# Rescheduling of the next batch's normalisation coefficients, the final batch's query preparation and the tail of the last attention block

A Trainium2 kernel in raw Bass, reviewed for correctness before it was run.

## The reference

~~~python
import numpy as np
import jax
import jax.numpy as jnp
def _softmax(x, axis=-1):
    return jax.nn.softmax(x, axis=axis)
def _gelu(x):
    return jax.nn.gelu(x, approximate=True)
def _silu(x):
    return jax.nn.silu(x)
def _sigmoid(x):
    return jax.nn.sigmoid(x)
def _layernorm(x, axis=-1, eps=1e-5):
    m = jnp.mean(x, axis=axis, keepdims=True)
    v = jnp.var(x, axis=axis, keepdims=True)
    return (x - m) / jnp.sqrt(v + eps)
def _scatter_add(tgt, idx, src, axis=0):
    return tgt.at[idx].add(src)
def _segment_sum(src, seg, n):
    return jax.ops.segment_sum(src, seg, n)
kernel_name = 'mk_conv_seq_d1_conv_nchw512_e7a863'
def setup_inputs(seed: int = 0):
    np.random.seed(seed)
    _w = jnp.asarray
    def _rec_inputs():
        import jax
        import jax.numpy as jnp
        _gk = jax.random.key(seed)
        x = -0.0001732 + 1 * jax.random.normal(jax.random.fold_in(_gk, 1), (4, 512, 48, 48), jnp.float32)
        return x
    x = _rec_inputs()
    def _L0_conv_setup():
        import jax, jax.numpy as jnp
        import numpy as np
        import math
        C = 512
        N_HEADS = 8
        N_GROUPS = 32
        EPS = 1e-05
        key = jax.random.key(seed)
        k1, k2, k3 = jax.random.split(key, 3)
        B, H, W = (4, 48, 48)
        x = jax.random.normal(k1, (B, C, H, W), dtype=jnp.float32)
        gn_w = jnp.ones((C,), jnp.float32)
        gn_b = jnp.zeros((C,), jnp.float32)
        qkv_w = jax.random.normal(k2, (3 * C, C), jnp.float32) * (1.0 / math.sqrt(C))
        qkv_b = jnp.zeros((3 * C,), jnp.float32)
        proj_w = jax.random.normal(k3, (C, C), jnp.float32) * (1.0 / math.sqrt(C))
        proj_b = jnp.zeros((C,), jnp.float32)
        return {'x': x, 'gn_w': gn_w, 'gn_b': gn_b, 'qkv_w': qkv_w, 'qkv_b': qkv_b, 'proj_w': proj_w, 'proj_b': proj_b}
    _L0_conv_all = _L0_conv_setup()
    _L0_conv_in = {k: v for k, v in _L0_conv_all.items() if k in ('gn_w', 'gn_b', 'qkv_w', 'qkv_b', 'proj_w', 'proj_b', )}
    del _L0_conv_all
    return {
        "x": x,
        "L0_conv_gn_w": _L0_conv_in["gn_w"],
        "L0_conv_gn_b": _L0_conv_in["gn_b"],
        "L0_conv_qkv_w": _L0_conv_in["qkv_w"],
        "L0_conv_qkv_b": _L0_conv_in["qkv_b"],
        "L0_conv_proj_w": _L0_conv_in["proj_w"],
        "L0_conv_proj_b": _L0_conv_in["proj_b"],
    }
def reference(x, L0_conv_gn_w, L0_conv_gn_b, L0_conv_qkv_w, L0_conv_qkv_b, L0_conv_proj_w, L0_conv_proj_b):
    import jax
    import jax.numpy as jnp
    def _L0_conv_ref(x, gn_w, gn_b, qkv_w, qkv_b, proj_w, proj_b):
        import jax, jax.numpy as jnp
        import numpy as np
        import math
        C = 512
        N_HEADS = 8
        N_GROUPS = 32
        EPS = 1e-05
        b, c, h, w = x.shape
        T = h * w
        xf = x.reshape(b, c, T)
        xg = xf.reshape(b, N_GROUPS, c // N_GROUPS, T)
        mean = xg.mean(axis=(2, 3), keepdims=True)
        var = xg.var(axis=(2, 3), keepdims=True)
        xn = (xg - mean) * jax.lax.rsqrt(var + EPS)
        xn = xn.reshape(b, c, T) * gn_w[None, :, None] + gn_b[None, :, None]
        qkv = jnp.einsum('oc,bct->bot', qkv_w, xn) + qkv_b[None, :, None]
        ch = c // N_HEADS
        qkv = qkv.reshape(b * N_HEADS, 3 * ch, T)
        q, k, v = jnp.split(qkv, 3, axis=1)
        scale = 1.0 / math.sqrt(math.sqrt(ch))
        weight = jnp.einsum('bct,bcs->bts', q * scale, k * scale)
        weight = jax.nn.softmax(weight.astype(jnp.float32), axis=-1).astype(qkv.dtype)
        a = jnp.einsum('bts,bcs->bct', weight, v).reshape(b, c, T)
        hout = jnp.einsum('oc,bct->bot', proj_w, a) + proj_b[None, :, None]
        return (xn + hout).reshape(b, c, h, w)
    def _gn(v, G=32, eps=1e-5):
        B_, C_, H_, W_ = v.shape
        g = v.reshape(B_, G, C_ // G, H_, W_)
        m = jnp.mean(g, axis=(2, 3, 4), keepdims=True)
        s = jnp.var(g, axis=(2, 3, 4), keepdims=True)
        return ((g - m) / jnp.sqrt(s + eps)).reshape(v.shape)
    def _ln_c(v, eps=1e-6):
        m = jnp.mean(v, axis=1, keepdims=True)
        s = jnp.var(v, axis=1, keepdims=True)
        return (v - m) / jnp.sqrt(s + eps)
    def _ln_t(v, eps=1e-5):
        m = jnp.mean(v, axis=-1, keepdims=True)
        s = jnp.var(v, axis=-1, keepdims=True)
        return (v - m) / jnp.sqrt(s + eps)
    def _to_tokens(v):
        B_, C_, H_, W_ = v.shape
        return v.reshape(B_, C_, H_ * W_).transpose(0, 2, 1)
    def _from_tokens(t, like):
        B_, C_, H_, W_ = like.shape
        return t.transpose(0, 2, 1).reshape(B_, C_, H_, W_)
    x = _L0_conv_ref(x, L0_conv_gn_w, L0_conv_gn_b, L0_conv_qkv_w, L0_conv_qkv_b, L0_conv_proj_w, L0_conv_proj_b)
    return x
_drawn_inputs = setup_inputs
def setup_inputs(seed=0):
    import zlib
    import numpy as np
    out = dict(_drawn_inputs(seed))
    spreads = {'L0_conv_gn_w': (1.0, 0.2),
     'L0_conv_gn_b': (0.0, 0.1),
     'L0_conv_qkv_b': (0.0, 0.1),
     'L0_conv_proj_b': (0.0, 0.1)}
    factors = {}
    for name, (base, spread) in spreads.items():
        noise = np.random.default_rng([zlib.crc32(name.encode()), seed]).standard_normal(out[name].shape)
        drawn = base * np.exp(spread * noise) if base else spread * noise
        out[name] = jnp.asarray(drawn.astype(out[name].dtype))
    for name, factor in factors.items():
        out[name] = (out[name] * factor).astype(out[name].dtype)
    return out
~~~

## The kernel before

This version passed the check below.

Parts that the change does not touch are left out, as marked.

~~~python
import concourse.bass as bass
from concourse import mybir
from contextlib import ExitStack
def attention_block_program(nc, x, gn_w, gn_b, wqkv_t, bqk, bv, wproj_t, bproj, att, out):
    fp32 = mybir.dt.float32
    fp32r = mybir.dt.float32r
    ALU = mybir.AluOpType
    ACT = mybir.ActivationFunctionType
    AX = mybir.AxisListType
    B, C, T = x.shape
    H = 8
    D = C // H
    CT = C // 128
    GROUP = C // 32
    EPS = 1e-5
    SCALE = float(D) ** -0.5
    PAIRS = H // 2
    N = 384
    CH = T // N
    QT = N // 128
    KT = T // 128
    STEPS = KT * CH
    BSTEPS = PAIRS * STEPS
    GS = 2
    SLOTS = STEPS // GS
    BLOCKS = PAIRS * CH
    BLOCK_SLOTS = KT // GS
    ADDS = KT - 1
    VG = KT // 3
    RING = 8
    PRIMED = 1
    PJ = CH * CT
    XPARTS = 3
    XW = T // XPARTS
    XITEMS = CT * XPARTS
    PIECES = 4
    FIN_AFTER = 2
    AHEAD = KT + 6
    UNIT_KEYS = (256, 512)
    EARLY_Q = 2
    PROBS_PRIMED = AHEAD + 1
    INNER, LAST = range(2)
    PARTS = 4
    SPREAD = (((0, 0, 2), (1, 2, 4)), ((3, 0, 1), (4, 1, 2), (5, 2, 4)), ((6, 0, 1), (7, 1, 2), (8, 2, 4)))
    LAST_OWN_Q = (((0, 0, 2), (1, 2, 4)), ((3, 0, 2), (4, 2, 4)), ((5, 0, 2), (6, 2, 4)), ((7, 0, 2), (8, 2, 4)))
    LAST_RUNS = ((13, (1, 1, 2)), (16, (1, 1, 1, 1)),
                 *((r + d, n) for r in (21, 30, 39) for d, n in ((0, (1, 1, 2)), (3, (1, 1, 2)), (6, (2, 2)))),
                 *((r, (2, 2)) for r in (48, 50, 52)))
    STATS_AT, STATS_EVERY = 44, 2
    MEAN_SLOT, VAR_SLOT, COEF_SLOT = 38, 47, 49
    NORM_AT, NORM_EVERY = 18, 2
    COEF_AT = (PAIRS - 2) * SLOTS + COEF_SLOT
    SPLIT_AT = 43
    def kind_of(p):
        return LAST if p == PAIRS - 1 else INNER
    def batch_plan(more_batches):
        before, after = ([[] for _ in range(PAIRS * SLOTS)] for _ in range(2))
        def whole(at, s, key):
            at[s].append((key, 0, PARTS))
        for p in range(PAIRS):
            s0, kind = p * SLOTS, kind_of(p)
            own_q = [("q", p, c) for c in range(EARLY_Q, CH)]
            next_k = [("k", p + 1, c) for c in range(CH)]
            next_q = [("q", p + 1, c) for c in range(EARLY_Q)]
            next_v = [("v", p + 1, g) for g in range(VG)]
            if kind == INNER:
                for n, key in enumerate(own_q + next_k + next_q + next_v):
                    for s, a, b in SPREAD[n % 3]:
                        before[s0 + n // 3 * BLOCK_SLOTS + s].append((key, a, b))
            else:
                for key, parts in zip(own_q, LAST_OWN_Q):
                    for s, a, b in parts:
                        before[s0 + s].append((key, a, b))
                if more_batches:
                    for key, (s, parts) in zip(next_k + next_q + next_v, LAST_RUNS):
                        done = 0
                        for n in parts:
                            before[s0 + s].append((key, done, done + n))
                            s, done = s + 1, done + n
            if p == PAIRS - 2 and more_batches:
                whole(before, s0 + MEAN_SLOT, ("groupmean", PAIRS, 0))
                whole(before, s0 + VAR_SLOT, ("groupvar", PAIRS, 0))
            for j in range(CH):
                if (p, j) != (PAIRS - 1, CH - 1):
                    whole(after, s0 + BLOCK_SLOTS * (j + 1) + FIN_AFTER, ("finish", p, j))
        return before, after
    def completed(items):
        return [key for key, _, b in items if b == PARTS]
    PLANS = [batch_plan(True), batch_plan(False)]
    TAIL = ("finish", PAIRS - 1, CH - 1)
    def stream_uses(plan):
        before, after = plan
        keys = [k for i in range(PAIRS * SLOTS) for k in completed(before[i] + after[i])] + [TAIL]
        return {k: n for n, k in enumerate(keys)}
    USES = [stream_uses(plan) for plan in PLANS]
    def prep_numbers(keys):
        return {k: n for n, k in enumerate(k for k in keys if k[0] in "qk")}
    PREPS = [prep_numbers(uses) for uses in USES]
    FIRST_BANKS = 5
# ... lines 100 to 110 left out
    FIRST = first_order()
    FIRST_USES = {k: (n % FIRST_BANKS, n // FIRST_BANKS)
                  for n, k in enumerate(k for k in FIRST if k[0] != "aux")}
    FIRST_PREPS = prep_numbers(FIRST_USES)
    FIRST_UNITS = [k for k in FIRST if k[0] == "aux"]
    def first_count(bank):
        return sum(1 for k, _ in FIRST_USES.values() if k == bank)
    def use(b, last, key):
        return 0, first_count(0) + len(USES[0]) * b + USES[last][key]
    def prep_number(b, last, key):
# ... lines 121 to 126 left out
    neg_rows = nc.dram_tensor("neg_rows", (2 * QT, 128), fp32, kind="Internal").ap()
# ... lines 128 to 133 left out
    with ExitStack() as ctx:
        def sb(name, shape, dt=fp32):
            return ctx.enter_context(nc.sbuf_tensor(name, shape, dt))
        def sem(name):
            return ctx.enter_context(nc.semaphore(name))
# ... lines 139 to 199 left out
        scores = ctx.enter_context(nc.psum_tensor("scores", [128, 2, 2, 512], fp32))
        oacc = ctx.enter_context(nc.psum_tensor("oacc", [128, 512], fp32))
        aux_banks = ctx.enter_context(nc.psum_tensor("aux_banks", [128, 2, 512], fp32))
        pool_bank = ctx.enter_context(nc.psum_tensor("pool_bank", [128, 512], fp32))
# ... lines 204 to 250 left out
        proj_full = sem("proj_full")
        proj_saved = sem("proj_saved")
        out_ready = sem("out_ready")
        stored = [sem(f"stored{i}") for i in range(2)]
        block = ctx.enter_context(nc.Block())
        def first_batch(k):
            return k == 0
        def wait_full(engine, u):
            engine.wait_ge(bank_full[u[0]], u[1] + 1)
        def wait_free(engine, u):
            engine.wait_ge(bank_free[u[0]], u[1] + 1)
        def units_done(b, s):
            return AHEAD + BSTEPS * b + s + 1
        def fin_steps(j):
            t = GS * (BLOCK_SLOTS * (j + 1) + FIN_AFTER) + GS
            return [t + i for i in range(PIECES)]
        def pieces_at():
            at = {}
            for p in range(PAIRS):
                for j in range(CH):
                    if (p, j) != (PAIRS - 1, CH - 1):
                        for i, t in enumerate(fin_steps(j)):
                            at.setdefault(p * STEPS + t, []).append((p * CH + j, i))
            return at
        PIECES_AT = pieces_at()
        def put_at():
            return {p * STEPS + fin_steps(j)[-1]: p * CH + j for p in range(PAIRS) for j in range(CH)
                    if (p, j) != (PAIRS - 1, CH - 1)}
        PUT_AT = put_at()
        LAST_S0 = (PAIRS - 1) * STEPS
        STATS_S0 = (PAIRS - 2) * STEPS
        STATS_STEPS = {STATS_S0 + STATS_AT + STATS_EVERY * n: n for n in range(XITEMS)}
        NORM_STEPS = {LAST_S0 + NORM_AT + NORM_EVERY * n: n for n in range(XITEMS)}
        @block.sync
        def _(sp):
# ... lines 286 to 289 left out
            def load_x(b, m):
                if m < XITEMS:
                    i, part = m // XPARTS, m % XPARTS
                else:
                    part, i = (m - XITEMS) // CT, (m - XITEMS) % CT
                buf = m % XPARTS
                sp.dma_start(xtile[:, buf, :], x[bass.ds(b, 1), i * 128:(i + 1) * 128, part * XW:(part + 1) * XW]
                             .rearrange("b c t -> (b c) t")).then_inc(x_in[buf], 16)
            def send_max(n, blk):
# ... lines 299 to 308 left out
            def put_block(b, blk):
                p, j = blk // CH, blk % CH
                sp.wait_ge(o_normed, PRIMED + BLOCKS * b + blk + 1)
                sp.dma_start(att[p, :, chunk(j)], o_norm[:, :]).then_inc(att_out, 16)
            def stream(b, last):
                before, _ = PLANS[last]
                nb = b + 1
                for s in range(BSTEPS):
# ... lines 317 to 334 left out
                    if s in PUT_AT:
                        blk = PUT_AT[s]
                        put_block(b, blk)
                        if blk == BLOCKS - 4:
                            sp.wait_ge(xn_ready, XITEMS * (b + 1 if last else b + 2))
                            sp.wait_ge(att_out, PRIMED + 16 * (BLOCKS * b + blk + 1))
                            load_att(b, 0)
                            load_att(b, 1)
                        elif blk == BLOCKS - 2:
                            sp.wait_ge(att_out, PRIMED + 16 * (BLOCKS * b + blk + 1))
                            load_next_att(b, 0)
                    if s % GS < GS - 1:
                        continue
                    for key in completed(before[s // GS]):
                        if key == ("q", p, CH - 1) and not (last and p == PAIRS - 1):
                            wait_full(sp, use(b, last, key))
                            load_weights(wq, (p + 1) % PAIRS, 0, wq_in)
                        elif key == ("k", p + 1, CH - 1) and not (last and p >= PAIRS - 2):
                            wait_full(sp, use(b, last, key))
                            load_weights(wk, (p + 2) % PAIRS, D, wk_in)
                        elif key == ("v", p + 1, VG - 1) and not (last and p >= PAIRS - 2):
                            wait_full(sp, use(b, last, key))
                            load_weights(wv, (p + 2) % PAIRS, 2 * D, wv_in)
            def load_att(b, tc):
# ... lines 359 to 361 left out
                sp.wait_ge(att_lo_ready, CT * (CH * b + tc + 1))
                load_att(b, tc + 2)
            def chan(ap, b, tc):
                return ap[bass.ds(b, 1), :, chunk(tc)].rearrange("b (k c) t -> c (b k) t", c=128)
            def projection(b):
                sp.wait_ge(pv_done, PRIMED + BSTEPS * (b + 1))
                sp.wait_ge(added, PRIMED + ADDS * BLOCKS * (b + 1))
                for tc in range(2):
                    sp.dma_start(xres(tc), chan(x, b, tc)).then_inc(xres_in[tc], 16)
                for tc in range(CH):
                    i = tc % 2
                    if tc == 2:
                        sp.wait_ge(att_out, PRIMED + 16 * BLOCKS * (b + 1))
                    if tc + 3 < CH:
                        load_next_att(b, tc + 1)
                    if tc == 0:
                        put_block(b, BLOCKS - 1)
                    sp.wait_ge(out_ready, PRIMED + PJ * b + CT * (tc + 1))
                    sp.dma_start(chan(out, b, tc), xres(i)).then_inc(stored[i], 16)
                    if tc + 2 < CH:
                        sp.wait_ge(stored[i], PRIMED + 16 * (CH // 2 * b + tc // 2 + 1))
                        sp.dma_start(xres(i), chan(x, b, tc + 2)).then_inc(xres_in[i], 16)
            for s in (att_out, stored[0], stored[1]):
                sp.sem_inc(s, PRIMED)
            for i in range(CT):
                sp.dma_start(xn[:, i, :], x[0, i * 128:(i + 1) * 128, :]).then_inc(x0_in[i], 16)
            load_weights(wk, 0, D, wk_in)
            load_weights(wq, 0, 0, wq_in)
            for dst, src in ((gw, gn_w), (gb, gn_b), (pb, bproj), (bvs, bv)):
                sp.dma_start(dst, src).then_inc(consts_in, 16)
            for dst, r in ((bias_q, 0), (bias_k, D)):
# ... lines 393 to 407 left out
            for i in range(2):
                sp.wait_ge(stored[i], PRIMED + 16 * (CH // 2) * B)
            sp.wait_ge(att_out, PRIMED + 16 * BLOCKS * B)
            for par in range(2):
                sp.wait_ge(seeds_in[par], 16 * BLOCKS // 2 * B)
            for signal in (wq_in, wk_in, wv_in):
                sp.wait_ge(signal, 32 * PAIRS * B)
        @block.tensor
        def _(pe):
# ... lines 417 to 451 left out
            def group_var(k, u):
                pe.wait_ge(dev_ready, k + 1)
                filled(mm(bank_for(u)[:, 0:CT], groups[:, :], tmp, start=True, stop=True), u)
            def finish(b, blk, u):
                pe.wait_ge(added, PRIMED + ADDS * (BLOCKS * b + blk + 1))
                to = bank_for(u)
                for e in range(2):
# ... lines 459 to 478 left out
            def make_pv(s, b, last):
                p, t = s // STEPS, s % STEPS
                kt = t % KT
                if t == 0 and p > 0:
                    wait_free(pe, use(b, last, ("v", p, VG - 1)))
                pe.wait_ge(probs_ready, PROBS_PRIMED + BSTEPS * b + s + 1)
                if kt == 0:
                    pe.wait_ge(o_saved, PRIMED + BLOCKS * b + p * CH + t // KT)
                for e in range(2):
                    ins = mm(oacc[head(e), 0:N], vals[p % 2][:, kt, head(e)],
                             prob(s)[:, e * N:(e + 1) * N], start=(kt == 0), stop=(kt == KT - 1))
                ins.then_inc(pv_done, 1)
            def unit_of_step(s, b, last):
# ... lines 492 to 494 left out
                p, qt, kc = unit
                if kc == 0 and qt % QT == 0:
                    if qt == 0:
                        wait_free(pe, use(b, last, ("k", p, CH - 1)))
                    wait_free(pe, use(b, last, ("q", p, qt // QT)))
                max_unit(AHEAD + BSTEPS * b + s, p, qt, kc)
            def behind(key, since, until, b, last):
                kind, p, i = key
                u = use(b, last, key)
                pairs = PAIRS * b + p
                if kind == "q":
                    if since == 0:
                        pe.wait_ge(wq_in, 32 * (pairs + 1))
                    prep(wq, i, u, since, until)
                elif kind == "k":
                    if since == 0:
                        pe.wait_ge(wk_in, 32 * (pairs + 1))
                    if p == PAIRS and i % 2 == 0:
                        pe.wait_ge(xn_ready, XITEMS * (b + 1) + CT * (i // 2 + 1))
                    prep(wk, i, u, since, until)
                elif kind == "v":
                    if since == 0:
                        pe.wait_ge(wv_in, 32 * (pairs + 1))
                    v_group(i, u, since, until)
                elif kind == "finish":
                    finish(b, p * CH + i, u)
                elif kind == "groupmean":
                    group_mean(b + 1, u)
                else:
                    group_var(b + 1, u)
            def stream(b, last):
                before, after = PLANS[last]
                pe.wait_ge(proj_saved, PRIMED + PJ * b)
                for i in range(PAIRS * SLOTS):
                    first, second = GS * i, GS * i + 1
                    unit_of_step(first, b, last)
                    make_scores(first, b)
                    make_scores(second, b)
                    unit_of_step(second, b, last)
                    for key, since, until in before[i]:
                        behind(key, since, until, b, last)
                    if i:
                        make_pv(first - 2, b, last)
                        make_pv(first - 1, b, last)
                    for key, since, until in after[i]:
                        behind(key, since, until, b, last)
                make_pv(BSTEPS - 2, b, last)
                make_pv(BSTEPS - 1, b, last)
            def projection(b, last):
                pe.wait_ge(wproj_lo_ready, 1)
                for tc in range(CH):
                    i = tc % 2
                    if tc == 1:
                        finish(b, BLOCKS - 1, use(b, last, TAIL))
                        if not last:
                            wait_free(pe, use(b, last, ("v", PAIRS, VG - 1)))
                    for low in range(2):
                        pe.wait_ge(att_lo_ready if low else att_hi_ready, CT * (CH * b + tc + 1))
                        products = ([(wproj_hi, att_lo[i])] if low
                                    else [(wproj_hi, att_hi[i]), (wproj_lo, att_hi[i])])
                        for ot in range(CT):
                            n = tc * CT + ot
                            if not low and n >= 4:
                                pe.wait_ge(proj_saved, PRIMED + PJ * b + n - 3)
                            for w, a in products:
                                for k in range(CT):
                                    ins = mm(scores[:, n // 2 % 2, n % 2, 0:N], w[:, k, ot * 128:(ot + 1) * 128],
                                             a[:, k, :], start=(not low and w is wproj_hi and k == 0),
                                             stop=(low == 1 and k == CT - 1))
                            if low:
                                ins.then_inc(proj_full, 1)
# ... lines 566 to 568 left out
            for key in FIRST:
                kind, i, j = key
                u = FIRST_USES.get(key)
                if kind == "groupmean":
                    group_mean(0, u)
                elif kind == "groupvar":
                    group_var(0, u)
                elif kind == "bias":
                    pe.wait_ge(wproj_in, 16)
                    pe.wait_ge(consts_in, 128)
                    to = bank_for(u)
                    for ot in range(CT):
                        for k in range(CT):
                            last = mm(to[:, ot:ot + 1], wproj_full[:, k, ot * 128:(ot + 1) * 128], bvs[:, k:k + 1],
                                      start=(k == 0), stop=(k == CT - 1))
                    filled(last, u)
                elif kind in ("q", "k"):
                    pe.wait_ge(wq_in if kind == "q" else wk_in, 32)
                    pe.wait_ge(xn_ready, CT * (j // 2 + 1))
                    prep(wq if kind == "q" else wk, j, u)
# ... lines 589 to 608 left out
        def _(act):
# ... lines 610 to 617 left out
            def sqrt(u):
                wait_free(act, u)
                a(root, gvar, ACT.Sqrt).then_inc(root_ready, 1)
            def normalize(n, k):
                part, i = n // CT, n % CT
                to = xn[:, i, part * XW:(part + 1) * XW]
                tile = to
                if not first_batch(k):
                    tile = xtile[:, n % XPARTS, :]
                    act.wait_ge(x_in[n % XPARTS], 16 * (2 * CT * (k - 1) + (XITEMS + n) // XPARTS + 1))
                act.wait_ge(coefs_ready, k + 1)
                a(to, tile, ACT.Identity, scale=next_a[:, i:i + 1], bias=next_b[:, i:i + 1]).then_inc(xn_ready, 1)
            def save_o(b, blk):
                act.wait_ge(pv_done, PRIMED + BSTEPS * b + KT * (blk + 1))
                act.wait_ge(o_normed, PRIMED + BLOCKS * b + blk)
                a(o_raw[:, :], oacc[:, 0:N], ACT.Copy).then_inc(o_saved, 1)
            def att_high(b, tc, rows=slice(0, CT)):
# ... lines 635 to 638 left out
            def exponentials(s, b):
                if s == 0:
                    act.wait_ge(out_ready, PRIMED + PJ * b)
                if s == RING // 2:
                    for i in range(2):
                        act.wait_ge(stored[i], PRIMED + 16 * (CH // 2) * b)
                if s >= RING:
                    gone = s - RING
                    act.wait_ge(pv_done, PRIMED + BSTEPS * b + gone + 1)
                    act.wait_ge(added, PRIMED + ADDS * (BLOCKS * b + gone // KT) + max(1, gone % KT))
                act.wait_ge(scores_full, BSTEPS * b + s + 1)
                a(prob(s).rearrange("p (h n) -> p h n", n=N), scores[:, s % 2, :, 0:N], ACT.Exp,
                  scale=SCALE).then_inc(probs_ready, 1)
            def seed(s, b, since=None):
                blk = s // KT
                if s % KT < 2:
                    act.wait_ge(seeds_in[blk % 2], 16 * (BLOCKS // 2 * b + blk // 2 + 1))
                if s < 2:
                    act.wait_ge(banks_opened, 1)
                    act.wait_ge(proj_saved, since)
                else:
                    act.wait_ge(probs_ready, PROBS_PRIMED + BSTEPS * b + s - 1)
# ... lines 661 to 673 left out
            def stream(b, last):
                before, after = PLANS[last]
                for i in range(PAIRS * SLOTS):
# ... lines 677 to 686 left out
                    for s in range(GS * i, GS * i + GS):
                        if s in NORM_STEPS and not last:
                            if NORM_STEPS[s] == 0:
                                wait_full(act, use(b, last, ("q", PAIRS - 1, CH - 1)))
                            normalize(NORM_STEPS[s], b + 1)
                    n = i - (PAIRS - 1) * SLOTS - SPLIT_AT
# ... lines 693 to 695 left out
            def projection(b, last):
                att_high(b, 1)
                act.wait_ge(res_coefs_ready, b + 1)
                for n in range(PJ):
                    act.wait_ge(proj_full, PJ * b + n + 1)
                    if n >= 8:
                        act.wait_ge(out_ready, PRIMED + PJ * b + n - 7)
                    else:
                        act.wait_ge(added, PRIMED + ADDS * BLOCKS * (b + 1) - (RING - 1 - n // 2))
                    a(proj_sb[:, n % 8, :], scores[:, n // 2 % 2, n % 2, 0:N], ACT.Identity,
                      bias=res_b[:, n % CT:n % CT + 1]).then_inc(proj_saved, 1)
                    if n % CT == CT - 1 and n // CT + 2 < CH:
                        att_high(b, n // CT + 2)
# ... lines 709 to 740 left out
        def _(dve):
            v = nc.vector
            NORM_LINKS = 7
            def low_part(hi, lo, c, bias, u, n):
                dve.wait_ge(hi_ready, n + 1)
                v.scalar_tensor_tensor(lo[:, chunk(c)], bank(u)[:, 0:N], bias, hi[:, chunk(c)].bitcast(fp32),
                                       ALU.add, ALU.subtract).then_inc(bank_free[u[0]], 1)
            def unit_max(n, qt, kc, rows_negated):
                dve.wait_ge(aux_full, n + 1)
# ... lines 750 to 753 left out
            def negate_max(j, n, sent):
# ... lines 755 to 758 left out
                if sent is None:
                    dve.wait_ge(negated, 1)
                else:
                    dve.wait_ge(negated, sent + 1)
                    dve.wait_ge(neg_out, 64 * sent)
                v.transpose(neg_cols[:, :], neg_max[:, :]).then_inc(neg_ready, 1)
            def take_stats(n, k):
                i, part = n // XPARTS, n % XPARTS
                if first_batch(k):
                    tile = xn[:, i, part * XW:(part + 1) * XW]
                    if part == 0:
                        dve.wait_ge(x0_in[i], 16)
                else:
                    tile = xtile[:, part, :]
                    dve.wait_ge(x_in[part], 16 * (2 * CT * (k - 1) + i + 1))
                if part == 0 and (i or not first_batch(k)):
                    dve.wait_ge(stats_done, CT * k + i)
                for c in range(2):
                    last = v.bn_stats(stats[:, 2 * part + c, :], tile[:, c * N:(c + 1) * N])
                last.then_inc(stats_taken, 1)
                if part == XPARTS - 1:
                    dve.wait_ge(stats_taken, XPARTS * (CT * k + i + 1))
                    v.memset(spare[:, :], 0.0)
                    v.bn_aggr(meanvar[:, i, :], stats[:, :, :]).then_inc(stats_done, 1)
            def link(ins, n):
                ins.then_inc(chain, 1)
                dve.wait_ge(chain, n)
            def deviations(k, u):
                at = NORM_LINKS * k
                wait_full(dve, u)
                if not first_batch(k):
                    dve.wait_ge(coefs_ready, k)
                v.tensor_tensor(dev, meanvar[:, :, 0], bank(u)[:, 0:CT], ALU.subtract)
                v.tensor_copy(gmean, bank(u)[:, 0:CT]).then_inc(bank_free[u[0]], 1)
                wait_free(dve, u)
                link(v.tensor_tensor(inv, dev, dev, ALU.mult), at + 1)
                v.tensor_tensor(tmp, inv, meanvar[:, :, 1], ALU.add).then_inc(dev_ready, 1)
            def group_variance(u):
                wait_full(dve, u)
                v.tensor_scalar_add(gvar, bank(u)[:, 0:CT], EPS).then_inc(bank_free[u[0]], 1)
            def coefs(k):
                at = NORM_LINKS * k + 1
                dve.wait_ge(root_ready, k + 1)
                dve.wait_ge(dev_ready, k + 1)
                link(v.reciprocal(inv, root), at + 1)
                link(v.tensor_tensor(tmp, inv, inv, ALU.mult), at + 2)
                link(v.tensor_tensor(tmp, tmp, gvar, ALU.mult), at + 3)
                link(v.tensor_scalar(tmp, tmp, -0.5, 1.5, ALU.mult, ALU.add), at + 4)
                link(v.tensor_tensor(inv, inv, tmp, ALU.mult), at + 5)
                if not first_batch(k):
                    dve.wait_ge(res_coefs_ready, k)
                v.tensor_tensor(next_a, inv, gw, ALU.mult).then_inc(chain, 1)
                dve.wait_ge(chain, at + 6)
                v.tensor_tensor(tmp, gmean, next_a, ALU.mult).then_inc(shift_ready, 1)
                dve.wait_ge(shift_ready, k + 1)
                v.tensor_tensor(next_b, gb, tmp, ALU.subtract).then_inc(coefs_ready, 1)
            def take_recip(b, blk, u, piece):
                n = BLOCKS * b + blk
                if piece == 0:
                    wait_full(dve, u)
                    dve.wait_ge(cols_ready, PRIMED + n)
                    v.transpose(turned[:, :], bank(u)[:, 0:N]).then_inc(bank_free[u[0]], 1)
                elif piece == 1:
                    wait_free(dve, u)
                    dve.wait_ge(recip_ready, PRIMED + n)
                    v.reciprocal(recip_cols[:, :], turned[:, :].rearrange("p (c r) -> p c r", r=32)[:, :, 0])\
                        .then_inc(cols_ready, 1)
                elif piece == 2:
                    dve.wait_ge(cols_ready, PRIMED + n + 1)
                    dve.wait_ge(o_normed, PRIMED + n)
                    v.transpose(recip[:, :].rearrange("p (c r) -> p c r", r=32),
                                recip_cols[:, :].rearrange("p (c o) -> p c o", o=1)
                                .broadcast_to([128, N // 32, 32])).then_inc(recip_ready, 1)
                else:
                    dve.wait_ge(recip_ready, PRIMED + n + 1)
                    dve.wait_ge(o_saved, PRIMED + n + 1)
                    dve.wait_ge(att_out, PRIMED + 16 * n)
                    v.tensor_tensor(o_norm[:, :], o_raw[:, :], recip[:, :], ALU.mult).then_inc(o_normed, 1)
            def att_low(b, tc, rows=slice(0, CT)):
                i = tc % 2
                dve.wait_ge(att_hi_ready, CT * (CH * b + tc) + rows.stop)
                v.tensor_tensor(att_lo[i][:, rows, :], att_raw[i][:, rows, :], att_hi[i][:, rows, :].bitcast(fp32),
                                ALU.subtract).then_inc(att_lo_ready, rows.stop - rows.start)
            def unit_of_step(s, b, last):
                unit = unit_at(s, last)
# ... lines 844 to 850 left out
            def behind(key, b, last):
                kind, p, i = key
                u = use(b, last, key)
                if kind == "q":
                    low_part(q_hi, q_lo, i, pair_bias(bias_q, p), u, prep_number(b, last, key))
                elif kind == "k":
                    low_part(k_hi[p % 2], k_lo[p % 2], i, pair_bias(bias_k, p), u,
                             prep_number(b, last, key))
                elif kind == "groupmean":
                    deviations(b + 1, u)
                elif kind == "groupvar":
                    group_variance(u)
            def low_parts(items):
                return [key for key in completed(items) if key[0] in "qk"]
            def stream(b, last):
                before, _ = PLANS[last]
                for i in range(PAIRS * SLOTS + 1):
                    for s in range(GS * i, min(GS * i + GS, BSTEPS)):
                        unit_of_step(s, b, last)
                        if s % GS == 0 and i:
                            for key in low_parts(before[i - 1]):
                                behind(key, b, last)
                        for blk, piece in PIECES_AT.get(s, ()):
                            take_recip(b, blk, use(b, last, ("finish", blk // CH, blk % CH)), piece)
                        if s in STATS_STEPS and not last:
                            take_stats(STATS_STEPS[s], b + 1)
                    if i == PAIRS * SLOTS:
                        for key in low_parts(before[i - 1]):
                            behind(key, b, last)
                    else:
                        for key in completed(before[i]):
                            if key[0] not in "qk":
                                behind(key, b, last)
                    if i == COEF_AT and not last:
                        coefs(b + 1)
                    n = i - (PAIRS - 1) * SLOTS - SPLIT_AT - 1
                    if 0 <= n < CT:
                        att_low(b, 0, slice(n, n + 1))
            def projection(b, last):
                att_low(b, 1)
                for piece in range(PIECES):
                    take_recip(b, BLOCKS - 1, use(b, last, TAIL), piece)
                for n in range(PJ):
                    tc, ot = n // CT, n % CT
                    i = tc % 2
                    if ot == 0 and 0 < tc < CH - 1:
                        att_low(b, tc + 1)
                    if ot == 0:
                        dve.wait_ge(xres_in[i], 16 * (CH // 2 * b + tc // 2 + 1))
                    dve.wait_ge(proj_saved, PRIMED + PJ * b + n + 1)
                    tile = xres(i)[:, ot, :]
                    v.scalar_tensor_tensor(tile, tile, res_a[:, ot:ot + 1], proj_sb[:, n % 8, :],
                                           ALU.mult, ALU.add).then_inc(out_ready, 1)
            for s in (o_normed, out_ready, cols_ready, recip_ready):
                dve.sem_inc(s, PRIMED)
            v.memset(ones[:, :], 1.0).then_inc(consts_made, 1)
            v.memset(neg_max[:, :], 0.0).then_inc(consts_made, 1)
            for n in range(XITEMS):
                take_stats(n, 0)
            deviations(0, FIRST_USES["groupmean", 0, 0])
            group_variance(FIRST_USES["groupvar", 0, 0])
            dve.wait_ge(consts_in, 128)
            coefs(0)
            u = FIRST_USES["bias", 0, 0]
            wait_full(dve, u)
            v.tensor_tensor(pb, pb, bank(u)[:, 0:CT], ALU.add).then_inc(bank_free[u[0]], 1)
            units = 0
            for kind, i, j in FIRST:
                u = FIRST_USES.get((kind, i, j))
                if kind == "q":
                    low_part(q_hi, q_lo, j, pair_bias(bias_q, 0), u, FIRST_PREPS[kind, i, j])
                elif kind == "k":
                    low_part(k_hi[0], k_lo[0], j, pair_bias(bias_k, 0), u, FIRST_PREPS[kind, i, j])
                elif kind == "aux":
                    unit_max(units, i, j, None)
                    units += 1
                    if units == QT * CH:
                        negate_max(0, units, None)
            dve.wait_ge(wproj_hi_ready, 1)
            v.tensor_tensor(wproj_lo[:, :, :], wproj_full, wproj_hi[:, :, :].bitcast(fp32),
                            ALU.subtract).then_inc(wproj_lo_ready, 1)
            def batch(b, last):
                dve.wait_ge(coefs_ready, b + 1)
                dve.wait_ge(out_ready, PRIMED + PJ * b)
                dve.wait_ge(proj_saved, PRIMED + PJ * b)
                wait_free(dve, FIRST_USES["bias", 0, 0])
                v.tensor_copy(res_a, next_a)
                v.tensor_tensor(res_b, next_b, pb, ALU.add).then_inc(res_coefs_ready, 1)
                stream(b, last)
                projection(b, last)
# ... lines 941 to 943 left out
        def _(pool):
            gp = nc.gpsimd
            def add(s, b):
                kt, blk = s % KT, s // KT
                if kt == 0:
# ... lines 949 to 951 left out
                if kt == 1:
                    if blk >= 2:
                        pool.wait_ge(o_normed, PRIMED + BLOCKS * b + blk - 1)
                    gp.tensor_tensor(acc, prob(s - 1), prob(s), ALU.add).then_inc(added, 1)
                else:
                    pool.wait_ge(added, PRIMED + ADDS * (BLOCKS * b + blk) + kt - 1)
                    gp.tensor_tensor(acc, acc, prob(s), ALU.add).then_inc(added, 1)
            pool.sem_inc(added, PRIMED)
            gp.memset(groups[:, :], 1.0 / GROUP).then_inc(masks_filled, 1)
# ... lines 961 to 969 left out
            def batch(b):
                pool.wait_ge(o_normed, PRIMED + BLOCKS * b)
                for s in range(BSTEPS):
                    add(s, b)
            for b in range(B):
                batch(b)
def kernel(**inputs):
# ... lines 977 to 981 left out
    B, C, HH, WW = x.shape
    H, CT = 8, C // 128
    D = C // H
# ... lines 985 to 999 left out
    aps = {n: nc.dram_tensor(n, v.shape, mybir.dt.from_np(v.dtype), kind="ExternalInput").ap()
           for n, v in arrays.items()}
    att = nc.dram_tensor("att", (CT, 128, HH * WW), fp32, kind="Internal").ap()
    out = nc.dram_tensor("out", (B, C, HH * WW), fp32, kind="ExternalOutput").ap()
# ... lines 1004 to 1007 left out
~~~

## The change

The change smooths the Vector engine's load. The coefficient chain of the next batch's group norm is cut into eight parts, one per slot, and its statistics start earlier. The last batch spreads its remaining query projections over more slots, since no next-batch work fills them. The last block's normalisation moves from before the projection loop to its third chunk, the reciprocal pieces are spaced further apart, and one PE wait thought to be covered already is dropped.

~~~diff
--- before.py
+++ after.py
@@ -42,15 +42,18 @@
     INNER, LAST = range(2)
     PARTS = 4
     SPREAD = (((0, 0, 2), (1, 2, 4)), ((3, 0, 1), (4, 1, 2), (5, 2, 4)), ((6, 0, 1), (7, 1, 2), (8, 2, 4)))
     LAST_OWN_Q = (((0, 0, 2), (1, 2, 4)), ((3, 0, 2), (4, 2, 4)), ((5, 0, 2), (6, 2, 4)), ((7, 0, 2), (8, 2, 4)))
+    FINAL_OWN_Q = (((0, 0, 1), (1, 1, 2), (3, 2, 3), (4, 3, 4)), ((5, 0, 1), (6, 1, 2), (7, 2, 3), (8, 3, 4)),
+                   ((12, 0, 1), (14, 1, 2), (16, 2, 3), (18, 3, 4)), ((21, 0, 1), (23, 1, 2), (25, 2, 3), (27, 3, 4)))
     LAST_RUNS = ((13, (1, 1, 2)), (16, (1, 1, 1, 1)),
                  *((r + d, n) for r in (21, 30, 39) for d, n in ((0, (1, 1, 2)), (3, (1, 1, 2)), (6, (2, 2)))),
                  *((r, (2, 2)) for r in (48, 50, 52)))
-    STATS_AT, STATS_EVERY = 44, 2
-    MEAN_SLOT, VAR_SLOT, COEF_SLOT = 38, 47, 49
+    STATS_AT, STATS_EVERY = 30, 2
+    MEAN_SLOT, VAR_SLOT, COEF_SLOT = 29, 38, 41
+    COEF_PARTS = 8
     NORM_AT, NORM_EVERY = 18, 2
-    COEF_AT = (PAIRS - 2) * SLOTS + COEF_SLOT
+    COEF_SLOTS = [(PAIRS - 2) * SLOTS + COEF_SLOT + n for n in range(COEF_PARTS)]
     SPLIT_AT = 43
     def kind_of(p):
         return LAST if p == PAIRS - 1 else INNER
     def batch_plan(more_batches):
@@ -67,9 +70,9 @@
                 for n, key in enumerate(own_q + next_k + next_q + next_v):
                     for s, a, b in SPREAD[n % 3]:
                         before[s0 + n // 3 * BLOCK_SLOTS + s].append((key, a, b))
             else:
-                for key, parts in zip(own_q, LAST_OWN_Q):
+                for key, parts in zip(own_q, LAST_OWN_Q if more_batches else FINAL_OWN_Q):
                     for s, a, b in parts:
                         before[s0 + s].append((key, a, b))
                 if more_batches:
                     for key, (s, parts) in zip(next_k + next_q + next_v, LAST_RUNS):
@@ -262,9 +265,9 @@
         def units_done(b, s):
             return AHEAD + BSTEPS * b + s + 1
         def fin_steps(j):
             t = GS * (BLOCK_SLOTS * (j + 1) + FIN_AFTER) + GS
-            return [t + i for i in range(PIECES)]
+            return [t, t + 1, t + 2, t + 4]
         def pieces_at():
             at = {}
             for p in range(PAIRS):
                 for j in range(CH):
@@ -373,9 +376,9 @@
                     if tc == 2:
                         sp.wait_ge(att_out, PRIMED + 16 * BLOCKS * (b + 1))
                     if tc + 3 < CH:
                         load_next_att(b, tc + 1)
-                    if tc == 0:
+                    if tc == 1:
                         put_block(b, BLOCKS - 1)
                     sp.wait_ge(out_ready, PRIMED + PJ * b + CT * (tc + 1))
                     sp.dma_start(chan(out, b, tc), xres(i)).then_inc(stored[i], 16)
                     if tc + 2 < CH:
@@ -523,9 +526,8 @@
                 else:
                     group_var(b + 1, u)
             def stream(b, last):
                 before, after = PLANS[last]
-                pe.wait_ge(proj_saved, PRIMED + PJ * b)
                 for i in range(PAIRS * SLOTS):
                     first, second = GS * i, GS * i + 1
                     unit_of_step(first, b, last)
                     make_scores(first, b)
@@ -543,9 +545,9 @@
             def projection(b, last):
                 pe.wait_ge(wproj_lo_ready, 1)
                 for tc in range(CH):
                     i = tc % 2
-                    if tc == 1:
+                    if tc == 2:
                         finish(b, BLOCKS - 1, use(b, last, TAIL))
                         if not last:
                             wait_free(pe, use(b, last, ("v", PAIRS, VG - 1)))
                     for low in range(2):
@@ -795,24 +797,33 @@
                 v.tensor_tensor(tmp, inv, meanvar[:, :, 1], ALU.add).then_inc(dev_ready, 1)
             def group_variance(u):
                 wait_full(dve, u)
                 v.tensor_scalar_add(gvar, bank(u)[:, 0:CT], EPS).then_inc(bank_free[u[0]], 1)
-            def coefs(k):
+            def coefs(k, part):
                 at = NORM_LINKS * k + 1
-                dve.wait_ge(root_ready, k + 1)
-                dve.wait_ge(dev_ready, k + 1)
-                link(v.reciprocal(inv, root), at + 1)
-                link(v.tensor_tensor(tmp, inv, inv, ALU.mult), at + 2)
-                link(v.tensor_tensor(tmp, tmp, gvar, ALU.mult), at + 3)
-                link(v.tensor_scalar(tmp, tmp, -0.5, 1.5, ALU.mult, ALU.add), at + 4)
-                link(v.tensor_tensor(inv, inv, tmp, ALU.mult), at + 5)
-                if not first_batch(k):
-                    dve.wait_ge(res_coefs_ready, k)
-                v.tensor_tensor(next_a, inv, gw, ALU.mult).then_inc(chain, 1)
-                dve.wait_ge(chain, at + 6)
-                v.tensor_tensor(tmp, gmean, next_a, ALU.mult).then_inc(shift_ready, 1)
-                dve.wait_ge(shift_ready, k + 1)
-                v.tensor_tensor(next_b, gb, tmp, ALU.subtract).then_inc(coefs_ready, 1)
+                if part:
+                    dve.wait_ge(chain, at + part)
+                if part == 0:
+                    dve.wait_ge(root_ready, k + 1)
+                    dve.wait_ge(dev_ready, k + 1)
+                    v.reciprocal(inv, root).then_inc(chain, 1)
+                elif part == 1:
+                    v.tensor_tensor(tmp, inv, inv, ALU.mult).then_inc(chain, 1)
+                elif part == 2:
+                    v.tensor_tensor(tmp, tmp, gvar, ALU.mult).then_inc(chain, 1)
+                elif part == 3:
+                    v.tensor_scalar(tmp, tmp, -0.5, 1.5, ALU.mult, ALU.add).then_inc(chain, 1)
+                elif part == 4:
+                    v.tensor_tensor(inv, inv, tmp, ALU.mult).then_inc(chain, 1)
+                elif part == 5:
+                    if not first_batch(k):
+                        dve.wait_ge(res_coefs_ready, k)
+                    v.tensor_tensor(next_a, inv, gw, ALU.mult).then_inc(chain, 1)
+                elif part == 6:
+                    v.tensor_tensor(tmp, gmean, next_a, ALU.mult).then_inc(shift_ready, 1)
+                else:
+                    dve.wait_ge(shift_ready, k + 1)
+                    v.tensor_tensor(next_b, gb, tmp, ALU.subtract).then_inc(coefs_ready, 1)
             def take_recip(b, blk, u, piece):
                 n = BLOCKS * b + blk
                 if piece == 0:
                     wait_full(dve, u)
@@ -880,20 +891,21 @@
                     else:
                         for key in completed(before[i]):
                             if key[0] not in "qk":
                                 behind(key, b, last)
-                    if i == COEF_AT and not last:
-                        coefs(b + 1)
+                    if i in COEF_SLOTS and not last:
+                        coefs(b + 1, COEF_SLOTS.index(i))
                     n = i - (PAIRS - 1) * SLOTS - SPLIT_AT - 1
                     if 0 <= n < CT:
                         att_low(b, 0, slice(n, n + 1))
             def projection(b, last):
                 att_low(b, 1)
-                for piece in range(PIECES):
-                    take_recip(b, BLOCKS - 1, use(b, last, TAIL), piece)
                 for n in range(PJ):
                     tc, ot = n // CT, n % CT
                     i = tc % 2
+                    if (tc, ot) == (2, 0):
+                        for piece in range(PIECES):
+                            take_recip(b, BLOCKS - 1, use(b, last, TAIL), piece)
                     if ot == 0 and 0 < tc < CH - 1:
                         att_low(b, tc + 1)
                     if ot == 0:
                         dve.wait_ge(xres_in[i], 16 * (CH // 2 * b + tc // 2 + 1))
@@ -909,9 +921,10 @@
                 take_stats(n, 0)
             deviations(0, FIRST_USES["groupmean", 0, 0])
             group_variance(FIRST_USES["groupvar", 0, 0])
             dve.wait_ge(consts_in, 128)
-            coefs(0)
+            for part in range(COEF_PARTS):
+                coefs(0, part)
             u = FIRST_USES["bias", 0, 0]
             wait_full(dve, u)
             v.tensor_tensor(pb, pb, bank(u)[:, 0:CT], ALU.add).then_inc(bank_free[u[0]], 1)
             units = 0
~~~

## The check

The check is the build for the chip, then a run in the instruction-level simulator with its race detector on. The run must end, and the outputs must be finite and agree with the reference within bounds. The ways it can end:

A. it passes
B. a data race: two accesses to the same memory (SBUF, PSUM or DRAM) that nothing orders, a PSUM bank conflict among them
C. a semaphore race: a wait that different increments can meet, or an increment or clear that is not ordered with a wait and can change what the wait sees
D. deadlock or hang: instructions wait on each other for ever, whether the build finds the cycle, the simulator stops, or the run times out
E. NaN or inf turns up in an output or on the way
F. wrong values: finite, but they differ from the reference by more than the check allows
G. a read of memory that was never written or still holds another tile's data, or an access out of bounds
H. the build refuses the kernel: no space, an operand or instruction that the hardware rules do not allow, or a check of the builder such as low-precision accumulation
I. the chip stops the program with an error

## The review, before the run

Constants: CT=4, CH=6, KT=18, STEPS=108, SLOTS=54, BLOCKS=24, PJ=24, NORM_LINKS=7.

**Least trusted place: `coefs(k, part)` and the semaphore `chain`.** Only visible Vector code increments it.
- `deviations` does so once, through `link(v.tensor_tensor(inv, dev, dev, ALU.mult), at + 1)`. Parts 0 to 5 of `coefs` do so once each. That is seven per k, matching `NORM_LINKS = 7`.
- Part 6 increments `shift_ready`, not `chain`.
- The new guard is `if part: dve.wait_ge(chain, at + part)` with `at = NORM_LINKS * k + 1`, and it covers every nonzero part.

For k=0, `at` is 1 and `chain` is 1 after `deviations`.

| part | waits for `chain` | `chain` afterwards |
|---|---|---|
| 0 | none | 2 |
| 1 | 2 | 3 |
| 2 | 3 | 4 |
| 3 | 4 | 5 |
| 4 | 5 | 6 |
| 5 | 6 | 7 |
| 6 | 7 | 7 |
| 7 | 8 | never reached |

The old code waited only on `shift_ready` before `next_b`, and its largest chain wait was `at + 6`.

A hidden priming of `chain` cannot rescue this. The old waits matched the increments exactly, so one extra count would have made each of them pass one instruction early, and that version passed the race check. The next increment is in `deviations(1, ...)`, later on the same in-order Vector stream, so it cannot arrive.

This happens in the prologue, at `for part in range(COEF_PARTS): coefs(0, part)`. `coefs_ready` stays 0, and ACT's `normalize` blocks on `act.wait_ge(coefs_ready, k + 1)`. `xn_ready` then stops, and PE's first q/k preparation blocks on `pe.wait_ge(xn_ready, ...)`. Everything stops before the first stream.

**Second doubtful place: `FINAL_OWN_Q`.** Its first entry runs at slots 0, 1, 3 and 4 of pair 3. `("finish", 2, 5)` lands at slot 108+54+2 = 164, which is slot 2 of pair 3. Both use bank 0, because `use` always returns bank 0.
- `stream_uses` numbers keys by completion, so the finish gets the lower number, while q issues its first part earlier.
- If `bank_for` waits for the previous use to be freed, PE waits at slot 0 for a finish that it issues only at slot 2. That is another hang.
- Without such a wait, the finish would land inside an open accumulation.
- `LAST_OWN_Q` avoids this by completing at slot 1. The other three new entries (5–8, 12–18, 21–27) fall between the finishes at 2, 11, 20 and 29.
- This concerns only the last batch, so it comes second.

**Removed `pe.wait_ge(proj_saved, PRIMED + PJ * b)`.** The scores banks are read by ACT in `projection` and then seeded by ACT. `seed` waits on `proj_saved` for s<2. `make_scores` is not shown but must follow the seed it accumulates on. Likely safe.

**Tail move.** PE issues the finish at tc=2, the Vector engine takes it at (2,0), and SP puts the block at tc=1.
- PE reaches tc=2 with n ≤ 7. It needs `att_low` for chunks 0 and 1, both issued earlier, and ACT's `n >= 8` wait does not yet apply.
- SP blocks in `put_block` after `load_next_att(b, 2)`, whose `att_low(b, 2)` runs at (1,0).
- xres for chunk 2 was requested at SP's tc=0.
- Chunk 5, which contains the last block, is loaded at tc=2 after the full `att_out` wait.
- No cycle found.

**Earlier statistics.** Twelve items at steps 30 to 52 end in slot 26, before the mean at 29, the variance at 38 and the coefficients at 41–48. Slots 29 and 38 are slot 2 of a nine-slot group, which `SPREAD` leaves free. `tmp` is rewritten only after `root_ready`, which follows the variance matmul. `next_a` is still guarded by `res_coefs_ready`.

**`fin_steps` ending at t+4.** The last piece falls at 324+96+4 = 424, below 432. `PUT_AT` derives from the same list, so SP and the Vector engine agree.

Operands, shapes, dtypes and arithmetic of the eight parts are those of the old chain. The Trainium skill's "VectorE: DVE Perf Modes" says a same-engine read-after-write needs a semaphore. Parts 1 to 6 keep that, and part 7 has it in `shift_ready`.

Chances: A 2%, B 1%, C 1%, D 94%, E 0.5%, F 0.5%, G 0.5%, H 0.5%, I 0%.

Forecast: D

## The result

The version deadlocked.

~~~text
DeadlockException: Deadlock detected!
simulate(): machine quiescent with 50 timeline(s) still parked — deadlock:
  core 0 I-1494: parked on DeviceAcquire { device: Engine { engine: PE, component: WAIT_STAGE }, role: OTHER, parts: DeviceParts { mask: 65535, mode: 0 } }
  core 0 I-1494: parked on SemWait { wait: SyncWait { sync_type: semaphore, id: 124, ant_name: Some("xn_ready"), wait_mode: sem_ge_imm, wait_value: Some(4), wait_reg: None }, receive_overhead_ns: 29 }
  core 0 I-1495: parked on DeviceAcquire { device: Engine { engine: PE, component: WAIT_STAGE }, role: OTHER, parts: DeviceParts { mask: 65535, mode: 0 } }
  core 0 I-1496: parked on DeviceAcquire { device: Engine { engine: PE, component: WAIT_STAGE }, role: OTHER, parts: DeviceParts { mask: 65535, mode: 0 } }
  core 0 I-1497: parked on DeviceAcquire { device: Engine { engine: PE, component: WAIT_STAGE }, role: OTHER, parts: DeviceParts { mask: 65535, mode: 0 } }
  core 0 I-1498: parked on DeviceAcquire { device: Engine { engine: PE, component: WAIT_STAGE }, role: OTHER, parts: DeviceParts { mask: 65535, mode: 0 } }
  core 0 I-1499: parked on DeviceAcquire { device: Engine { engine: PE, component: WAIT_STAGE }, role: OTHER, parts: DeviceParts { mask: 65535, mode: 0 } }
  core 0 I-1500: parked on DeviceAcquire { device: Engine { engine: PE, component: WAIT_STAGE }, role: OTHER, parts: DeviceParts { mask: 65535, mode: 0 } }
  core 0 I-1501: parked on DeviceAcquire { device: Engine { engine: PE, component: WAIT_STAGE }, role: OTHER, parts: DeviceParts { mask: 65535, mode: 0 } }
  core 0 I-30339: parked on SemWait { wait: SyncWait { sync_type: semaphore, id: 120, ant_name: Some("coefs_ready"), wait_mode: sem_ge_imm, wait_value: Some(1), wait_reg: None }, receive_overhead_ns: 8 }
  core 0 I-30341: parked on DeviceAcquire { device: Engine { engine: Activation, component: WAIT_STAGE }, role: OTHER, parts: DeviceParts { mask: 65535, mode: 0 } }
  core 0 I-30343: parked on DeviceAcquire { device: Engine { engine: Activation, component: WAIT_STAGE }, role: OTHER, parts: DeviceParts { mask: 65535, mode: 0 } }
  core 0 I-30345: parked on DeviceAcquire { device: Engine { engine: Activation, component: WAIT_STAGE }, role: OTHER, parts: DeviceParts { mask: 65535, mode: 0 } }
  core 0 I-30347: parked on DeviceAcquire { device: Engine { engine: Activation, component: WAIT_STAGE }, role: OTHER, parts: DeviceParts { mask: 65535, mode: 0 } }
  core 0 I-30349: parked on DeviceAcquire { device: Engine { engine: Activation, component: WAIT_STAGE }, role: OTHER, parts: DeviceParts { mask: 65535, mode: 0 } }
[cut]
~~~

## The repair

A later version passed the same check. Against the failing version:

~~~diff
--- before.py
+++ after.py
@@ -37,19 +37,19 @@
     FIN_AFTER = 2
     AHEAD = KT + 6
     UNIT_KEYS = (256, 512)
     EARLY_Q = 2
     PROBS_PRIMED = AHEAD + 1
     INNER, LAST = range(2)
     PARTS = 4
     SPREAD = (((0, 0, 2), (1, 2, 4)), ((3, 0, 1), (4, 1, 2), (5, 2, 4)), ((6, 0, 1), (7, 1, 2), (8, 2, 4)))
     LAST_OWN_Q = (((0, 0, 2), (1, 2, 4)), ((3, 0, 2), (4, 2, 4)), ((5, 0, 2), (6, 2, 4)), ((7, 0, 2), (8, 2, 4)))
-    FINAL_OWN_Q = (((0, 0, 1), (1, 1, 2), (3, 2, 3), (4, 3, 4)), ((5, 0, 1), (6, 1, 2), (7, 2, 3), (8, 3, 4)),
+    FINAL_OWN_Q = (((0, 0, 2), (1, 2, 4)), ((4, 0, 1), (6, 1, 2), (8, 2, 3), (10, 3, 4)),
                    ((12, 0, 1), (14, 1, 2), (16, 2, 3), (18, 3, 4)), ((21, 0, 1), (23, 1, 2), (25, 2, 3), (27, 3, 4)))
     LAST_RUNS = ((13, (1, 1, 2)), (16, (1, 1, 1, 1)),
                  *((r + d, n) for r in (21, 30, 39) for d, n in ((0, (1, 1, 2)), (3, (1, 1, 2)), (6, (2, 2)))),
                  *((r, (2, 2)) for r in (48, 50, 52)))
     STATS_AT, STATS_EVERY = 30, 2
     MEAN_SLOT, VAR_SLOT, COEF_SLOT = 29, 38, 41
     COEF_PARTS = 8
     NORM_AT, NORM_EVERY = 18, 2
     COEF_SLOTS = [(PAIRS - 2) * SLOTS + COEF_SLOT + n for n in range(COEF_PARTS)]
@@ -794,19 +794,19 @@
                 v.tensor_copy(gmean, bank(u)[:, 0:CT]).then_inc(bank_free[u[0]], 1)
                 wait_free(dve, u)
                 link(v.tensor_tensor(inv, dev, dev, ALU.mult), at + 1)
                 v.tensor_tensor(tmp, inv, meanvar[:, :, 1], ALU.add).then_inc(dev_ready, 1)
             def group_variance(u):
                 wait_full(dve, u)
                 v.tensor_scalar_add(gvar, bank(u)[:, 0:CT], EPS).then_inc(bank_free[u[0]], 1)
             def coefs(k, part):
                 at = NORM_LINKS * k + 1
-                if part:
+                if 0 < part < COEF_PARTS - 1:
                     dve.wait_ge(chain, at + part)
                 if part == 0:
                     dve.wait_ge(root_ready, k + 1)
                     dve.wait_ge(dev_ready, k + 1)
                     v.reciprocal(inv, root).then_inc(chain, 1)
                 elif part == 1:
                     v.tensor_tensor(tmp, inv, inv, ALU.mult).then_inc(chain, 1)
                 elif part == 2:
                     v.tensor_tensor(tmp, tmp, gvar, ALU.mult).then_inc(chain, 1)
~~~

## Which parts matter

Each of these was run through the same check:

- only the part of the repair at lines 46 to 46 (from `FINAL_OWN_Q = (((0, 0, 1), (1, 1, 2), (3, 2, 3), (4, 3, 4)), ((5, 0, 1`) of the failing version: deadlocked, as before
- only the part of the repair at lines 803 to 803 (from `if part:`) of the failing version: deadlocked, as before

## Why

Two independent faults deadlock this version. The run shown stops at the first.

**First fault: the guard in `coefs`.** The lines are:

- `at = NORM_LINKS * k + 1`
- `if part:`
- `dve.wait_ge(chain, at + part)`

The printed Vector code increments `chain` seven times per k: once in `deviations`, through `link`, and once in each of parts 0 to 5. Part 6 increments `shift_ready` instead. The guard nevertheless covers part 7.

For k=0, `at` is 1. Part 6 waits for 7 and passes. Part 7 waits for 8 while `chain` stands at 7. The old code's largest `chain` wait was `at + 6`; `next_b` waited only for `shift_ready`.

In code order on the Vector engine, the waiter is part 7 in the prologue loop `coefs(0, part)`. The next increment is in `deviations(b + 1, u)`, reached only inside `stream`, after that loop. The Vector engine therefore waits for an instruction behind it in its own stream.

Part 7 is also where `coefs_ready` is incremented, so that semaphore stays at 0.

- The tool shows a `coefs_ready` wait with `wait_value: Some(1)`. This fits `act.wait_ge(coefs_ready, k + 1)` at k=0, and instructions near it are parked on the Activation engine.
- Without `normalize`, `xn_ready` does not rise. PE stands at `xn_ready` with `wait_value: Some(4)`, which is `CT * (j // 2 + 1)` for j of 0 or 1.

The Vector engine's own parked line is not in the printed part of the message.

**Second fault: the first tuple of `FINAL_OWN_Q`.** In the last batch, `("q", 3, 2)` is issued in parts at slots 0, 1, 3 and 4 of pair 3, which are slots 162, 163, 165 and 166. `("finish", 2, 5)` is issued at 108 + 54 + 2 = 164.

`stream_uses` numbers a key by its completion. The finish therefore gets the number directly before q, and `use` puts both in bank 0. In PE code order, q's first part (162) comes before the finish (164). If q's first part waits until the bank's previous use is freed, PE waits for a finish it has not yet issued. The body of `bank_for` is left out, so this wait is inferred.

**What the repair does.**
- `if 0 < part < COEF_PARTS - 1:` removes the unmeetable wait. It is a cure: part 7 still has `dve.wait_ge(shift_ready, k + 1)`, which orders it after part 6's write of `tmp`.
- The first tuple `((0, 0, 2), (1, 2, 4))` completes q at slot 1, before the finish at slot 2. Issue order and numbering agree again, as in `LAST_OWN_Q`.

The runs of parts decide that both hunks are needed, since either alone still deadlocked. With only the guard repaired, the remaining difference is the `FINAL_OWN_Q` lines, so they hold a second deadlock. That run's message is not printed.

The move of the second tuple from slots 5–8 to 4–10 lies in the same hunk. Both versions fit between the finishes at 2 and 11, so by count it seems unnecessary (not run).

The dropped `proj_saved` wait, the moved tail, the earlier statistics and the new `fin_steps` all stay in the passing version. They are not causes.

## On a chip

The first fault would hang a chip as well: no instruction the Vector engine can still reach raises `chain` to 8, and the Trainium skill's page "Debugging Trainium Hangs" lists an unsatisfiable set of semaphore waits as a cause of kernel hangs. The second would hang too if the inferred bank wait is there. Nothing was run on a chip.

## The review in hindsight

The forecast was right, and the deciding step was the table of `chain` waits against increments: part 7 waits for 8 and `chain` stands at 7. The review then checked where the next increment lies, "in `deviations(1, ...)`, later on the same in-order Vector stream", which rules out late rescue. The chain it predicted, `coefs_ready` to `xn_ready` to PE, is what the tool printed.

The review also found the second fault, with the right slots (0, 1, 3, 4 around the finish at 2) and the reason inferred above (numbering by completion against issue order). It left the outcome open between a hang and a disturbed accumulation because `bank_for` is left out. The run with only the guard repaired settles that it is a deadlock.

Its doubts about the removed `proj_saved` wait and the tail move ended in "Likely safe" and "No cycle found". The passing version keeps both changes.

## What to carry to other kernels

When a linked chain of operations is split into numbered parts with one generic wait, tabulate for each part the value waited for and the count at that point. A link that signals a different semaphore breaks the formula for the part after it. When work on a shared bank is spread over more slots, list every other use of that bank between its first and last part, and check that use numbers follow the order of issue. After finding one deadlock, go on looking: here either repair alone still deadlocked.
